# Linear attention and top-2 mixture-of-experts layer over eight batches

A Trainium2 kernel in raw Bass, and a series of changes to it. Each change is traced through the code, then its result is given.

The kernel pipelines eight batches of 1024 tokens: `step(f, par)` runs the attention front of batch `f` beside the shared-expert and routing work of batch `f - 1`. The pool engine scatters every token row twice into `slots_dram`, grouped by expert, and the kernel then walks 136 units of 128 slot rows through a ring of `QU = 4` buffers `xb`, `yb` and `yi`. In a unit TensorE transposes `xb`, VectorE copies the result to `xbT` in `x_copy`, the expert's gate, up and down products run, and the pool engine scatters `yb` into `routed_dram`. A last pass, `combine` on VectorE and `final` on ScalarE, weights the two routed rows of each token, normalises the sum and leaves it in `res`, which SP stores. The engines are ordered by hand-written semaphores, and VectorE orders its own dependent instructions with the `dve` count held in `base` and `n`.

## The inputs

The reference program's inputs, by name, type and shape:

~~~text
L0_attn_x: float32 [8, 1024, 128]
L0_attn_W_qkv: float32 [128, 384]
L0_attn_b_qkv: float32 [384]
L0_attn_W_proj: float32 [128, 128]
L0_attn_b_proj: float32 [128]
L0_ffn_ln_scale: float32 [128]
L0_ffn_ln_bias: float32 [128]
L0_ffn_gate_w: float32 [8, 128]
L0_ffn_Wg: float32 [8, 128, 256]
L0_ffn_Wu: float32 [8, 128, 256]
L0_ffn_Wd: float32 [8, 256, 128]
L0_ffn_sWg: float32 [128, 256]
L0_ffn_sWu: float32 [128, 256]
L0_ffn_sWd: float32 [256, 128]
~~~

## The kernel

This version passes the check below. Parts that the changes do not touch are left out, as marked.

~~~python
import concourse.bass as bass
from concourse import mybir
from contextlib import ExitStack
P = 128
E = 128
B, S = 8, 1024
NT = S // P
HEADS, D = 16, 8
INTER = 256
IC = INTER // P
NE = 8
TOK = B * S
CAP = TOK + P
ROW = E + 2
UNITS = 2 * TOK // P + NE
SLOTS = NE * CAP + NE * P
PADS = 2 * (NE * P + NE * P)
QU = 4
LN_EPS = 1e-5
EPS = 1e-5
SHIFT = 17
DVE_PAIR = 152
DVE_C = 32
KEEP = 2 * NT * E + 3 * NT
def program(nc, x, w_qkv, b_qkv, w_proj, b_proj, ln_scale, ln_bias, gate_w, wg, wu, wd, swg, swu, swd, out):
    f32, bf16, i32 = mybir.dt.float32, mybir.dt.bfloat16, mybir.dt.int32
    ALU, ACT, AX = mybir.AluOpType, mybir.ActivationFunctionType, mybir.AxisListType
# ... lines 28 to 30 left out
    slots_dram = nc.dram_tensor("slots_dram", (SLOTS, ROW), f32, kind="Internal").ap()
    routed_dram = nc.dram_tensor("routed_dram", (2 * TOK + PADS, E), f32, kind="Internal").ap()
    routed_v = routed_dram[0:2 * TOK, :].rearrange("(b p t) f -> b p (t f)", b=B, p=P)
    keep_dram = nc.dram_tensor("keep_dram", (B, P, KEEP), f32, kind="Internal").ap()
    ctx = ExitStack()
    with ctx:
        def sb(name, shape, dt=f32):
            return ctx.enter_context(nc.sbuf_tensor(name, shape, dt))
        def pb(name):
            return ctx.enter_context(nc.psum_tensor(name, [P, 512], f32))
        def sem(name):
            return ctx.enter_context(nc.semaphore(name))
# ... lines 43 to 118 left out
        slot_f = sb("slot_f", [P, 2 * NT])
        act_g = sb("act_g", [P, 2, INTER])
        hid = sb("hid", [P, 2, INTER])
        hidT = sb("hidT", [P, 2, INTER])
        xb = [sb(f"xb{i}", [P, ROW]) for i in range(QU)]
        xbT = sb("xbT", [P, 2, P])
        yb = [sb(f"yb{i}", [P, E]) for i in range(QU)]
        yi = [sb(f"yi{i}", [P, 1], i32) for i in range(QU)]
# ... lines 127 to 144 left out
        shift = sb("shift", [P, NT])
        bank_t = [pb("bank_t0"), pb("bank_t1")]
        bank_p = [pb("bank_p0"), pb("bank_p1")]
        bank_g = [pb("bank_g0"), pb("bank_g1")]
        bank_h = [pb("bank_h0"), pb("bank_h1")]
        w_loaded, sw_loaded, ew_loaded = sem("w_loaded"), sem("sw_loaded"), sem("ew_loaded")
        x_loaded = [sem("x_loaded0"), sem("x_loaded1")]
        consts = sem("consts")
        spare_in = sem("spare_in")
        setup = sem("setup")
        setup_ps = sem("setup_ps")
        attn_ps, xnT_ps, q_ps, kv_ps, sum_ps = sem("attn_ps"), sem("xnT_ps"), sem("q_ps"), sem("kv_ps"), sem("sum_ps")
        uT_ps, logit_ps, rank_ps = sem("uT_ps"), sem("logit_ps"), sem("rank_ps")
        gu_ps, ht_ps, y_ps, xbT_ps = sem("gu_ps"), sem("ht_ps"), sem("y_ps"), sem("xbT_ps")
        cnt_ps = sem("cnt_ps")
        xnT_sb, q_exp, kv_exp, uT_sb, r_done = sem("xnT_sb"), sem("q_exp"), sem("kv_exp"), sem("uT_sb"), sem("r_done")
        silu, ht_sb, y_sb = sem("silu"), sem("ht_sb"), sem("y_sb")
        out_add = sem("out_add")
        dve = sem("dve")
        dve_passed, pool_passed = sem("dve_passed"), sem("pool_passed")
        att_sb, pq_sb, pk_sb, kvm_sb, xn_sb, u_sb = sem("att_sb"), sem("pq_sb"), sem("pk_sb"), sem("kvm_sb"), sem("xn_sb"), sem("u_sb")
        x1_done = sem("x1_done")
        r_ready, oh_ready, slots_ready, keep_ready = sem("r_ready"), sem("oh_ready"), sem("slots_ready"), sem("keep_ready")
        hid_sb, xbT_sb, yi_sb = sem("hid_sb"), sem("xbT_sb"), sem("yi_sb")
        pads_ready, table_ready = sem("pads_ready"), sem("table_ready")
        res_ready = sem("res_ready")
        scattered = [sem("scattered0"), sem("scattered1")]
        kept = [sem("kept0"), sem("kept1")]
        pads_in = sem("pads_in")
        xb_in = [sem(f"xb_in{i}") for i in range(QU)]
        y_out = [sem(f"y_out{i}") for i in range(QU)]
        c_in = [sem("c_in0"), sem("c_in1")]
        stored = [sem("stored0"), sem("stored1")]
        def of(b, n, k=0):
            return b * n + k
        def is_int(b):
            return isinstance(b, int)
        def schedule(eng, step, back):
            step(1, 1)
            step(2, 0)
            with eng.Fori(0, (B - 4) // 2) as j:
                step(j * 2 + 3, 1)
                step(j * 2 + 4, 0)
            step(B - 1, 1)
            back(B - 1, 1)
        block = ctx.enter_context(nc.Block())
        @block.sync
        def _(sp):
            sp.dma_start(xin[0][:, :, :], x_v[0, :, :]).then_inc(x_loaded[0], 16)
            sp.dma_start(wqkv[:, :], w_qkv).then_inc(w_loaded, 16)
            for i in range(3):
                sp.dma_start(bias3[i:i + 1, :], b_qkv.rearrange("(a n) -> a n", a=1)).then_inc(w_loaded, 16)
            sp.dma_start(gate_t[:, :], gate_w.rearrange("e f -> f e"), allow_slow_non_contiguous=True).then_inc(w_loaded, 16)
            sp.dma_start(ln_sc[:, :], ln_scale.rearrange("(f a) -> f a", a=1)).then_inc(w_loaded, 16)
            sp.dma_start(ln_bi[:, :], ln_bias.rearrange("(f a) -> f a", a=1)).then_inc(w_loaded, 16)
            sp.dma_start(xin[1][:, :, :], x_v[1, :, :]).then_inc(x_loaded[1], 16)
            sp.dma_start(swgu[:, 0:INTER], swg).then_inc(sw_loaded, 16)
            sp.dma_start(swgu[:, INTER:2 * INTER], swu).then_inc(sw_loaded, 16)
            sp.dma_start(swdn[:, :].rearrange("p (c n) -> p c n", c=IC), swd.rearrange("(c p) n -> p c n", p=P)).then_inc(sw_loaded, 16)
            sp.dma_start(wgu[:, :, 0:INTER], wg.rearrange("e p n -> p e n")).then_inc(ew_loaded, 16)
            sp.dma_start(wgu[:, :, INTER:2 * INTER], wu.rearrange("e p n -> p e n")).then_inc(ew_loaded, 16)
            for e in range(NE):
                sp.dma_start(wdn[:, e, :].rearrange("p (c n) -> p c n", c=IC), wd[e, :, :].rearrange("(c p) n -> p c n", p=P)).then_inc(ew_loaded, 16)
            sp.wait_ge(consts, 1)
            sp.dma_start(slots_dram[NE * CAP:SLOTS, :].rearrange("(p e) n -> p (e n)", p=P),
                         spare_rows[:, :, :].rearrange("p e n -> p (e n)")).then_inc(spare_in, 16)
            def store(k, par):
                sp.wait_ge(keep_ready, of(k, 1, 1))
                sp.wait_ge(y_sb, of(k, NT, NT))
                sp.dma_start(keep_dram[ds(k, 1), :, :].rearrange("b p n -> (b p) n"), keep[par][:, :]).then_inc(kept[par], 16)
            def step(f, par):
                if not is_int(f) or f < B - 1:
                    sp.wait_ge(x1_done, f)
                    sp.dma_start(xin[1 - par][:, :, :], x_v[ds(f + 1, 1), :, :].rearrange("b p (t n) -> (b p) t n", t=NT)).then_inc(x_loaded[1 - par], 16)
                store(f - 1, 1 - par)
            schedule(sp, step, store)
            sp.wait_ge(table_ready, 1)
            sp.wait_ge(pads_in, 16 * NE)
            sp.wait_ge(spare_in, 16)
            for i in range(2):
                sp.wait_ge(scattered[i], 16 * 2 * NT * (B // 2))
            def load_unit(n, i):
                row = sp.value_load(unit_row[0:1, ds(n, 1)], min_val=0, max_val=SLOTS - P)
                sp.dma_start(xb[i][:, :], slots_dram[ds(row, P), :]).then_inc(xb_in[i], 16)
            for i in range(QU):
                load_unit(i, i)
            with sp.Fori(1, UNITS // QU) as j:
                for i in range(QU):
                    sp.wait_ge(xbT_ps, of(j, QU, i - QU + 1))
                    sp.wait_ge(yi_sb, of(j, QU, i - QU + 1))
                    load_unit(j * QU + i, i)
# ... lines 236 to 239 left out
            def load_c(b, par):
                sp.dma_start(keep[par][:, :], keep_dram[ds(b, 1), :, :].rearrange("b p n -> (b p) n")).then_inc(c_in[par], 16)
                sp.dma_start(yin[par][:, :, :, :].rearrange("p t k n -> p (t k n)"), routed_v[ds(b, 1), :, :].rearrange("b p n -> (b p) n")).then_inc(c_in[par], 16)
            def store_c(b, par):
                sp.wait_ge(out_add, of(b, NT, NT))
                sp.dma_start(out_v[ds(b, 1), :, :].rearrange("b p n -> (b p) n"), res[par][:, :, :].rearrange("p t n -> p (t n)")).then_inc(stored[par], 16)
            load_c(0, 0)
            load_c(1, 1)
            with sp.Fori(0, (B - 2) // 2) as j:
                for i in range(2):
                    store_c(j * 2 + i, i)
# ... lines 251 to 253 left out
            for i in range(2):
                sp.wait_ge(stored[i], 16 * (B // 2))
        @block.gpsimd
        def _(pool):
            g = nc.gpsimd
            n = [0]
            def link(ins):
                n[0] += 1
                ins.then_inc(setup, 1)
            link(g.memset(ident[:, :], 0.0))
            link(g.memset(ones[:, :], 1.0))
            link(g.memset(ones_bf[:, :], 1.0))
# ... lines 266 to 272 left out
            link(g.memset(total_bf[:, :], 0.0))
            link(g.iota(rank_of[:, :], [[-1, NE]], base=NE, channel_multiplier=0, allow_small_or_imprecise_dtypes=True))
            for e in range(NE):
                link(g.memset(region[:, e:e + 1], float(e * CAP)))
            link(g.iota(tok2[:, :].rearrange("p (b t) -> p b t", b=B), [[2 * S, B], [2, NT]], base=0, channel_multiplier=2 * NT, allow_small_or_imprecise_dtypes=True))
            link(g.iota(unit_no[:, :], [[1, UNITS]], base=0, channel_multiplier=0, allow_small_or_imprecise_dtypes=True))
            link(g.iota(part_no[:, :], [[0, NE]], base=0, channel_multiplier=1, allow_small_or_imprecise_dtypes=True))
            pool.wait_ge(setup, n[0])
            link(g.affine_select(out=ident[:, :], in_=ident[:, :], compare_op=ALU.not_equal, fill=1.0, base=0, pattern=[[-1, P]], channel_multiplier=1))
            link(g.affine_select(out=tri[:, :], in_=tri[:, :], compare_op=ALU.is_gt, fill=0.0, base=0, pattern=[[1, P]], channel_multiplier=-1))
            link(g.affine_select(out=lower8[:, :, :], in_=lower8[:, :, :], compare_op=ALU.is_ge, fill=0.0, base=0, pattern=[[1, NE], [-1, NE]], channel_multiplier=0))
            link(g.affine_select(out=head_mask[:, :], in_=head_mask[:, :], compare_op=ALU.is_ge, fill=0.0, base=0, pattern=[[-D, HEADS]], channel_multiplier=1))
            link(g.iota(pad_rows[:, :, E:E + 1], [[2 * P, NE], [0, 1]], base=2 * TOK, channel_multiplier=2, allow_small_or_imprecise_dtypes=True))
            link(g.iota(spare_rows[:, :, E:E + 1], [[2, NE], [0, 1]], base=2 * TOK + 2 * NE * P, channel_multiplier=2 * NE, allow_small_or_imprecise_dtypes=True))
            pool.wait_ge(setup, n[0])
            g.affine_select(out=head_mask[:, :], in_=head_mask[:, :], compare_op=ALU.is_ge, fill=0.0, base=D - 1, pattern=[[D, HEADS]], channel_multiplier=-1).then_inc(consts, 1)
            def scatter(k, par):
                pool.wait_ge(slots_ready, of(k, 1, 1))
                pool.sem_inc(pool_passed, 1)
                for t in range(NT):
                    for c in range(2):
                        g.indirect_dma_start(slots_dram, bass.IndirectOffsetOnAxis(ap=slot_i[par][:, c * NT + t:c * NT + t + 1], axis=0),
                                             u_row[par][:, t, :], None).then_inc(scattered[par], 16)
            scatter(0, 0)
            with pool.Fori(0, (B - 2) // 2) as j:
                scatter(j * 2 + 1, 1)
                scatter(j * 2 + 2, 0)
            scatter(B - 1, 1)
            pool.wait_ge(pads_ready, 1)
            for e in range(NE):
                g.indirect_dma_start(slots_dram, bass.IndirectOffsetOnAxis(ap=pad_i[:, e:e + 1], axis=0), pad_rows[:, e, :], None).then_inc(pads_in, 16)
            def scatter_y(n_, i):
                pool.wait_ge(y_sb, n_ + TOK // P + 1)
                pool.wait_ge(yi_sb, n_ + 1)
                pool.sem_inc(pool_passed, 1)
                g.indirect_dma_start(routed_dram, bass.IndirectOffsetOnAxis(ap=yi[i][:, 0:1], axis=0), yb[i][:, :], None).then_inc(y_out[i], 16)
            with pool.Fori(0, UNITS // QU) as j:
                for i in range(QU):
                    scatter_y(j * QU + i, i)
        @block.tensor
        def _(pe):
            mm = nc.tensor.matmul
            pe.wait_ge(consts, 1)
            pe.wait_ge(setup_ps, 1)
            mm(bank_h[0][:, 0:NE], ones[:, :], gate_s[:, :], start=True, stop=True)
            mm(bank_h[0][:, NE:2 * NE], ln_bi_w[:, :], gate_t[:, :], start=True, stop=True).then_inc(setup_ps, 1)
            def attn(k):
                pe.wait_ge(kvm_sb, of(k, 1, 1))
                pe.wait_ge(pq_sb, of(k, 2, 2))
                for i in range(4):
                    if i < 2:
                        pe.wait_ge(pk_sb, of(k, 4, 4))
                    else:
                        pe.wait_ge(att_sb, of(k, 4, i - 1))
                    for h in range(2):
                        t = 2 * i + h
                        last = mm(bank_p[i % 2][:, 256 * h:256 * h + E + HEADS], pqT[:, t * P:(t + 1) * P], kvm[:, :], start=True, stop=True)
                    last.then_inc(attn_ps, 1)
            def front(f):
                pe.wait_ge(xn_sb, of(f, 1, 1))
                for i in range(2):
                    if is_int(f) and f < 2:
                        if f == 1:
                            pe.wait_ge(kvm_sb, 1)
# ... lines 337 to 341 left out
                    for t in range(4 * i, 4 * i + 4):
                        last = nc.tensor.transpose(bank_t[i][:, (t % 4) * P:(t % 4 + 1) * P], xn[:, t, :], ident[:, :])
                    last.then_inc(xnT_ps, 1)
                for i in range(2):
                    pe.wait_ge(xnT_sb, of(f, 2, i + 1))
                    if not is_int(f) or f > 0:
                        pe.wait_ge(att_sb, of(f, 4, i - 1))
                    mm(bank_p[i][:, :], bias_bf[:, 0:E], ones_bf[:, :], start=True, stop=False)
# ... lines 350 to 366 left out
            def gate_up(n_, i, xT, w):
                if not is_int(n_) or n_ >= 2:
                    pe.wait_ge(hid_sb, n_ - 1)
                mm(bank_g[i][:, :], xT, w, start=True, stop=True).then_inc(gu_ps, 1)
            def hid_t(n_, i):
                pe.wait_ge(hid_sb, n_ + 1)
                if not is_int(n_) or n_ >= 2:
                    pe.wait_ge(ht_sb, n_ - 1)
                for c in range(IC):
                    last = nc.tensor.transpose(bank_h[i][:, c * P:(c + 1) * P], hid[:, i, c * P:(c + 1) * P], ident[:, :])
                last.then_inc(ht_ps, 1)
            def down(n_, i, w):
                pe.wait_ge(ht_sb, n_ + 1)
                if not is_int(n_) or n_ >= 2:
                    pe.wait_ge(y_sb, n_ - 1)
                for c in range(IC):
                    last = mm(bank_h[i][:, INTER:INTER + E], hidT[:, i, c * P:(c + 1) * P], w(c), start=c == 0, stop=c == IC - 1)
                last.then_inc(y_ps, 1)
            def back(k, par):
                for i in range(2):
                    pe.wait_ge(u_sb, of(k, 2, i + 1))
                    if not is_int(k) or k < B - 1:
                        if i == 0:
                            pe.wait_ge(kvm_sb, of(k, 1, 2))
                        else:
                            pe.wait_ge(xnT_sb, of(k, 2, 4))
                    else:
                        if i == 1:
                            pe.wait_ge(slots_ready, k)
                    for t in range(4 * i, 4 * i + 4):
                        last = nc.tensor.transpose(bank_t[i][:, (t % 4) * P:(t % 4 + 1) * P], u_row[par][:, t, 0:E], ident[:, :])
                    last.then_inc(uT_ps, 1)
                pe.wait_ge(uT_sb, of(k, 2, 2))
                for t in range(NT):
                    last = mm(bank_t[1][:, t * NE:(t + 1) * NE], uT[:, t * P:(t + 1) * P], gate_c[:, :], start=True, stop=True)
                last.then_inc(logit_ps, 1)
                for t in range(NT + 2):
                    n_ = k * NT + t
                    if t < NT:
                        gate_up(n_, t % 2, uT[:, t * P:(t + 1) * P], swgu[:, :])
                    if t >= 2:
                        down(n_ - 2, t % 2, lambda c: swdn[:, c * E:(c + 1) * E])
                    if 1 <= t <= NT:
                        hid_t(n_ - 1, (t - 1) % 2)
                    if t == 4:
                        pe.wait_ge(oh_ready, of(k, 1, 1))
                        o = bank_t[1]
                        oh = oh_bf[:, :, :].rearrange("p t e -> p (t e)")
                        mm(o[:, 64:128], tri[:, :], oh, start=True, stop=False)
                        for s in range(1, NT):
                            mm(o[:, 64 + s * NE:128], ones_bf[:, 0:P], oh[:, 0:(NT - s) * NE], start=False, stop=False)
                        mm(o[:, 64:128], ones_bf[:, 0:P], total_bf[:, :].unsqueeze(1).to_broadcast([P, NT, NE]), start=False, stop=True).then_inc(rank_ps, 1)
            def step(f, par):
                attn(f - 1)
                front(f)
                back(f - 1, 1 - par)
            def last_back(k, par):
                attn(k)
                back(k, par)
# ... lines 426 to 428 left out
            pe.wait_ge(sw_loaded, 16 * 3)
            schedule(pe, step, last_back)
            pe.wait_ge(oh_ready, B + 1)
            mm(bank_t[0][:, 0:NE], ones_bf[:, 0:P], total_bf[:, :], start=True, stop=True).then_inc(cnt_ps, 1)
            N0 = TOK // P
            pe.wait_ge(ew_loaded, 16 * (2 + NE))
            pe.wait_ge(table_ready, 1)
            def unit(j, i, first, final):
                n_ = j * QU + i
                e = pe.value_load(unit_e[0:1, ds(n_, 1)], min_val=0, max_val=NE - 1)
                pe.wait_ge(xbT_sb, n_ + 1)
                pe.wait_ge(hid_sb, n_ + N0 - 1)
                mm(bank_g[i % 2][:, :], xbT[:, i % 2, :], wgu[:, ds(e, 1), :].rearrange("p e n -> p (e n)"), start=True, stop=True).then_inc(gu_ps, 1)
                if not (final and i == QU - 1):
                    nx = (i + 1) % QU
                    pe.wait_ge(xb_in[nx], (j + (i + 1) // QU) * 16 + 16)
                    if not first or i >= 1:
                        pe.wait_ge(xbT_sb, n_)
                    nc.tensor.transpose(bank_t[nx % 2][:, 0:E], xb[nx][:, 0:E], ident[:, :]).then_inc(xbT_ps, 1)
                if not first or i >= 2:
                    routed_down(n_ - 2, i % 2)
                if not first or i >= 1:
                    hid_t(n_ + N0 - 1, (i + 1) % 2)
            def routed_down(n_, i):
                e = pe.value_load(unit_e[0:1, ds(n_, 1)], min_val=0, max_val=NE - 1)
                down(n_ + N0, i, lambda c: wdn[:, ds(e, 1), c * E:(c + 1) * E].rearrange("p e n -> p (e n)"))
            pe.wait_ge(xb_in[0], 16)
            nc.tensor.transpose(bank_t[0][:, 0:E], xb[0][:, 0:E], ident[:, :]).then_inc(xbT_ps, 1)
            NJ = UNITS // QU
            for i in range(QU):
                unit(0, i, True, False)
            with pe.Fori(1, NJ - 1) as j:
                for i in range(QU):
                    unit(j, i, False, False)
            for i in range(QU):
                unit(NJ - 1, i, False, True)
            routed_down(UNITS - 2, UNITS % 2)
            hid_t(UNITS - 1 + N0, (UNITS - 1) % 2)
            routed_down(UNITS - 1, (UNITS - 1) % 2)
        @block.scalar
        def _(act):
            A = nc.scalar.activation
            def front(f):
                for i in range(2):
                    act.wait_ge(xnT_ps, of(f, 2, i + 1))
                    A(xnT[:, i * 512:(i + 1) * 512], bank_t[i][:, :], ACT.Copy).then_inc(xnT_sb, 1)
                for i in range(2):
                    act.wait_ge(q_ps, of(f, 2, i + 1))
                    A(q_e[:, i, :], bank_p[i][:, :], ACT.Exp, bias=minus1[:, 0:1]).then_inc(q_exp, 1)
                for i in range(4):
                    act.wait_ge(kv_ps, of(f, 4, i + 1))
                    o = bank_p[i % 2][:, :].rearrange("p (h n) -> p h n", h=2)
                    A(v1[:, 2 * i:2 * i + 2, 0:E], o[:, :, E:2 * E], ACT.Copy)
                    A(k_e[:, i % 2, :, :], o[:, :, 0:E], ACT.Exp, bias=minus1[:, 0:1]).then_inc(kv_exp, 1)
            def silu_of(n_, i):
                act.wait_ge(gu_ps, n_ + 1)
                A(act_g[:, i, :], bank_g[i][:, 0:INTER], ACT.Silu).then_inc(silu, 1)
            def ht_of(n_, i):
                act.wait_ge(ht_ps, n_ + 1)
                A(hidT[:, i, :], bank_h[i][:, 0:INTER], ACT.Copy).then_inc(ht_sb, 1)
            def back(k, par):
                for i in range(2):
                    act.wait_ge(uT_ps, of(k, 2, i + 1))
                    A(uT[:, i * 512:(i + 1) * 512], bank_t[i][:, :], ACT.Copy).then_inc(uT_sb, 1)
                for t in range(NT + 2):
                    n_ = k * NT + t
                    if t < NT:
                        silu_of(n_, t % 2)
                    if t >= 2:
                        act.wait_ge(y_ps, n_ - 1)
                        A(keep[par][:, (NT + t - 2) * E:(NT + t - 1) * E], bank_h[t % 2][:, INTER:INTER + E], ACT.Copy).then_inc(y_sb, 1)
                    if 1 <= t <= NT:
                        ht_of(n_ - 1, (t - 1) % 2)
                act.wait_ge(r_ready, of(k, 1, 1))
                A(r_exp[:, :, :], r_in[:, :, :], ACT.Exp).then_inc(r_done, 1)
            def step(f, par):
                front(f)
                back(f - 1, 1 - par)
# ... lines 507 to 510 left out
            def unit(j, i, first):
                n_ = j * QU + i
                silu_of(n_ + N0, i % 2)
                if not first or i >= 2:
                    y_of(n_ - 2, (i - 2) % QU, j, first)
                if not first or i >= 1:
                    ht_of(n_ + N0 - 1, (i - 1) % 2)
            def y_of(n_, i, j, first):
                act.wait_ge(y_ps, n_ + N0 + 1)
                if not first:
                    act.wait_ge(y_out[i], (j - (1 if i >= 2 else 0)) * 16)
                A(yb[i][:, :], bank_h[i % 2][:, INTER:INTER + E], ACT.Copy).then_inc(y_sb, 1)
            for i in range(QU):
                unit(0, i, True)
            for i in range(QU):
# ... lines 526 to 528 left out
                ht_of(n_ + N0 - 1, (i - 1) % 2)
            with act.Fori(2, UNITS // QU) as j:
                for i in range(QU):
                    unit(j, i, False)
# ... lines 533 to 535 left out
            def final(b, par):
                for t in range(NT):
                    act.wait_ge(res_ready, of(b, NT, t + 1))
                    A(res[par][:, t, :], res[par][:, t, :], ACT.Identity, bias=shift[:, t:t + 1]).then_inc(out_add, 1)
            with act.Fori(0, B // 2) as j:
                final(j * 2, 0)
                final(j * 2 + 1, 1)
        @block.vector
        def _(dv):
            v = nc.vector
            base, n = [0], [0]
            def inc(ins):
                n[0] += 1
                ins.then_inc(dve, 1)
                return n[0]
            def wait(k=None):
                dv.wait_ge(dve, base[0] + (n[0] if k is None else k))
            def link(ins):
                inc(ins)
                wait()
            def rsqrt(dst, var, w, filler=()):
                it = iter(filler)
                def go(ins):
                    k = inc(ins)
                    for fn in it:
                        fn()
                        break
                    wait(k)
                go(v.tensor_scalar(dst.bitcast(i32), var.bitcast(i32), -0.5, float(0x5f3759df), ALU.mult, ALU.add))
                t = nt_[:, 0:w]
                for _ in range(3):
                    go(v.tensor_tensor(t, dst, dst, ALU.mult))
                    go(v.scalar_tensor_tensor(out=t, in0=t, scalar=-0.5, in1=var, op0=ALU.mult, op1=ALU.mult))
                    go(v.scalar_tensor_tensor(out=dst, in0=t, scalar=1.5, in1=dst, op0=ALU.add, op1=ALU.mult))
                for fn in it:
                    fn()
            def stats(src, st):
                for t in range(NT):
                    last = v.bn_stats(st[:, t, :], src(t))
                link(last)
            def aggr(st, mv):
                dv.sem_inc(dve_passed, 1)
                for t in range(NT):
                    last = v.bn_aggr(mv[:, t, :], st[:, t, :])
                link(last)
            minus_one = v.memset(minus1[:, :], -1.0)
            inc(minus_one)
            link(v.memset(bias_acc[:, :], 0.0))
            link(v.memset(bias_bf[:, :], 0.0))
            dv.wait_ge(consts, 1)
            dv.wait_ge(w_loaded, 16 * 7)
            link(v.tensor_scalar(bias3[0:3, 0:2 * E], bias3[0:3, 0:2 * E], 1.0, None, ALU.add))
            for i in range(3):
                link(v.tensor_copy(bias_part[0:3, :], bias3[0:3, :]))
                link(v.scalar_tensor_tensor(out=bias_acc[0:3, :], in0=bias_part[0:3, :], scalar=ident[0:3, i:i + 1], in1=bias_acc[0:3, :], op0=ALU.mult, op1=ALU.add))
                if i < 2:
                    link(v.tensor_tensor(bias3[0:3, :], bias3[0:3, :], bias_part[0:3, :], ALU.subtract))
# ... lines 593 to 595 left out
            dv.wait_ge(setup_ps, 2)
            v.tensor_copy(gate_b[:, :], bank_h[0][:, NE:2 * NE])
            v.scalar_tensor_tensor(out=gate_c[:, :], in0=bank_h[0][:, 0:NE], scalar=-1.0 / E, in1=gate_s[:, :], op0=ALU.mult, op1=ALU.add).then_inc(setup_ps, 1)
            def ln1(f, par, combined):
                xt = xin[par]
                dv.wait_ge(x_loaded[par], (f - par) * 8 + 16)
                stats(lambda t: xt[:, t, :], st_1)
                aggr(st_1, mv_1)
                link(v.tensor_scalar(ve[:, NT:2 * NT], mv_1[:, :, 1], LN_EPS, None, ALU.add))
                if not combined:
                    rsqrt(r_41[:, NT:2 * NT], ve[:, NT:2 * NT], NT)
            def xn_of(t, par, last=False):
                ins = v.tensor_scalar(xn[:, t, :], xin[par][:, t, :], mv_1[:, t, 0:1], r_41[:, NT + t:NT + t + 1], ALU.subtract, ALU.mult)
                if last:
                    ins.then_inc(xn_sb, 1)
            def phi_q(f, i):
                dv.wait_ge(q_exp, of(f, 2, i + 1))
                v.scalar_tensor_tensor(out=pqT[:, i * 512:(i + 1) * 512], in0=q_e[:, i, :], scalar=1.0, in1=bank_p[i][:, :],
                                       op0=ALU.min, op1=ALU.max).then_inc(pq_sb, 1)
            def phi_k(f, i):
                dv.wait_ge(kv_exp, of(f, 4, i + 1))
                v.scalar_tensor_tensor(out=pk[:, 2 * i:2 * i + 2, :], in0=k_e[:, i % 2, :, :], scalar=1.0,
                                       in1=bank_p[i % 2][:, :].rearrange("p (h n) -> p h n", h=2)[:, :, 0:E],
                                       op0=ALU.min, op1=ALU.max).then_inc(pk_sb, 1)
            def kv_mask(f):
                dv.wait_ge(sum_ps, of(f, 1, 1))
                v.tensor_tensor(kvm[:, 0:E].rearrange("p (h m) -> p h m", m=D), bank_t[0][:, 0:E].rearrange("p (h m) -> p h m", m=D),
                                head_mask[:, :].unsqueeze(2).to_broadcast([P, HEADS, D]), ALU.mult)
                v.tensor_scalar(kvm[:, E:E + HEADS], head_mask[:, :], bank_t[0][:, E:E + 1], None, ALU.mult).then_inc(kvm_sb, 1)
            def back(k, par, f):
                kp = keep[par]
# ... lines 627 to 677 left out
                def bc(a):
                    return a.unsqueeze(2).to_broadcast([P, NT, NE])
                def per_e(a):
                    return a.unsqueeze(1).to_broadcast([P, NT, NE])
                def lk(ins):
                    k_ = inc(ins)
                    count[0] += 1
                    if count[0] % 3 == 0:
                        for fn in units:
                            fn()
                            break
                    wait(k_)
# ... lines 690 to 711 left out
            def kept_at(k, par):
                return (k - par) * 8
            def scattered_at(k, par):
                return (k - par) * (8 * 2 * NT)
            def hidden(n_, i):
                dv.wait_ge(silu, n_ + 1)
                v.tensor_tensor(hid[:, i, :], act_g[:, i, :], bank_g[i][:, INTER:2 * INTER], ALU.mult).then_inc(hid_sb, 1)
            def back_end(k, par, rest):
                kp = keep[par]
                done = NT - len(rest)
                while done < 5:
                    rest.pop(0)()
                    done += 1
                dv.wait_ge(oh_ready, of(k, 1, 1))
                link(v.tensor_reduce(total_new[:, :], oh_bf[:, :, :].rearrange("p t e -> p e t"), AX.X, ALU.add))
                dv.wait_ge(rank_ps, of(k, 1, 1))
                inc(v.tensor_tensor(total[:, :], total[:, :], total_new[:, :], ALU.add))
                link(v.tensor_tensor(pos[:, :, :], bank_t[1][:, 64:128].rearrange("p (t e) -> p t e", e=NE), region[:, :].unsqueeze(1).to_broadcast([P, NT, NE]), ALU.add))
                inc(v.tensor_copy(total_bf[:, :], total[:, :]))
                inc(v.tensor_tensor(oh1[:, :, :], oh1[:, :, :], pos[:, :, :], ALU.mult))
                link(v.tensor_tensor(oh2[:, :, :], oh2[:, :, :], pos[:, :, :], ALU.mult))
                inc(v.tensor_reduce(slot_f[:, 0:NT], oh1[:, :, :], AX.X, ALU.add))
                link(v.tensor_reduce(slot_f[:, NT:2 * NT], oh2[:, :, :], AX.X, ALU.add))
                v.tensor_copy(slot_i[par][:, :], slot_f[:, :]).then_inc(slots_ready, 1)
                for fn in rest:
                    fn()
                dv.wait_ge(r_done, of(k, 1, 1))
                link(v.tensor_reduce(esum[:, :], r_exp[:, :, 0:NE], AX.X, ALU.add))
                link(v.scalar_tensor_tensor(out=den[:, :], in0=esum[:, :], scalar=EPS, in1=r_exp[:, :, NE], op0=ALU.mult, op1=ALU.add))
                link(v.tensor_scalar(den[:, :], den[:, :], 1.0, None, ALU.add))
                w0 = 2 * NT * E + NT
                link(v.reciprocal(kp[:, w0:w0 + NT], den[:, :]))
                v.tensor_tensor(kp[:, w0 + NT:w0 + 2 * NT], kp[:, w0:w0 + NT], r_exp[:, :, NE], ALU.mult).then_inc(keep_ready, 1)
            def step(f, par):
                back_end(f - 1, 1 - par, back(f - 1, 1 - par, f))
            ln1(0, 0, False)
            for t in range(NT):
                xn_of(t, 0, t == NT - 1)
            phi_q(0, 0)
            phi_q(0, 1)
            for i in range(4):
                phi_k(0, i)
            kv_mask(0)
            dv.wait_ge(xnT_ps, 2)
            ln1(1, 1, False)
            for t in range(NT):
                xn_of(t, 1, t == NT - 1)
            step(1, 1)
            step(2, 0)
            start = base[0] + n[0]
            LOOPS = (B - 4) // 2
            with dv.Fori(0, LOOPS) as j:
                base[0], n[0] = j * DVE_PAIR + start, 0
                step(j * 2 + 3, 1)
                step(j * 2 + 4, 0)
                assert n[0] == DVE_PAIR, f"DVE_PAIR = {n[0]}"
            base[0], n[0] = start + LOOPS * DVE_PAIR, 0
            step(B - 1, 1)
            back_end(B - 1, 1, back(B - 1, 1, None))
            dv.wait_ge(slots_ready, B)
            v.tensor_copy(total_bf[:, :], total[:, :]).then_inc(oh_ready, 1)
            dv.wait_ge(cnt_ps, 1)
            link(v.tensor_copy(cnt[:, :], bank_t[0][:, 0:NE]))
            inc(v.tensor_tensor(pad_f[:, :], cnt[:, :], region[:, :], ALU.add))
            link(v.tensor_scalar(tl_i[:, :], cnt[:, :], float(P - 1), None, ALU.add))
            inc(v.tensor_tensor(pad_f[:, :], pad_f[:, :], part_no[:, :], ALU.add))
            link(v.tensor_scalar(tl_s[:, :], tl_i[:, :], 7, None, ALU.arith_shift_right))
            v.tensor_copy(pad_i[:, :], pad_f[:, :]).then_inc(pads_ready, 1)
            link(v.tensor_copy(tl[:, :], tl_s[:, :]))
# ... lines 781 to 785 left out
            link(v.tensor_tensor(past[:, :, :], past[:, :, :], gain[:, :].unsqueeze(1).to_broadcast([P, UNITS, NE]), ALU.mult))
            link(v.tensor_reduce(pk_sum[:, :], past[:, :, :], AX.X, ALU.add))
            link(v.scalar_tensor_tensor(out=pk_i[:, :], in0=unit_no[:, :], scalar=float(P), in1=pk_sum[:, :], op0=ALU.mult, op1=ALU.add))
            inc(v.tensor_scalar(unit_row[:, :], pk_i[:, :], (1 << SHIFT) - 1, None, ALU.bitwise_and))
            link(v.tensor_scalar(unit_w[:, :], pk_i[:, :], SHIFT, None, ALU.arith_shift_right))
            inc(v.tensor_copy(unit_ef[:, :], unit_w[:, :]))
            v.tensor_scalar(unit_e[:, :], unit_w[:, :], float(NE - 1), None, ALU.min).then_inc(table_ready, 1)
            wait()
            N0 = TOK // P
            def x_copy(j, i, first):
                n_ = j * QU + i
                dv.wait_ge(xbT_ps, n_ + 1)
                v.tensor_copy(xbT[:, i % 2, :], bank_t[i % 2][:, 0:E]).then_inc(xbT_sb, 1)
                if not first:
                    dv.wait_ge(y_out[i], j * 16)
                v.tensor_scalar(yi[i][:, :], xb[i][:, E + 1:E + 2], unit_ef[:, ds(n_, 1)], xb[i][:, E:E + 1], ALU.not_equal, ALU.add).then_inc(yi_sb, 1)
            dv.wait_ge(xb_in[0], 16)
            x_copy(0, 0, True)
            for i in range(1, QU):
                x_copy(0, i, True)
                hidden(N0 + i - 1, (i - 1) % 2)
            with dv.Fori(1, UNITS // QU) as j:
                for i in range(QU):
                    x_copy(j, i, False)
                    hidden(j * QU + (i + N0 - 1), (i - 1) % 2)
            hidden(UNITS - 1 + N0, (UNITS - 1) % 2)
            def combine(b, par):
                kp = keep[par]
                w0 = 2 * NT * E + NT
                y = yin[par]
                dv.wait_ge(c_in[par], (b - par) * 16 + 32)
                for t in range(NT):
                    last = v.scalar_tensor_tensor(out=y[:, t, 0, :], in0=y[:, t, 0, :], scalar=kp[:, w0 + t:w0 + t + 1], in1=kp[:, (NT + t) * E:(NT + t + 1) * E], op0=ALU.mult, op1=ALU.add)
                link(last)
                for t in range(NT):
                    last = v.scalar_tensor_tensor(out=y[:, t, 0, :], in0=y[:, t, 1, :], scalar=kp[:, w0 + NT + t:w0 + NT + t + 1], in1=y[:, t, 0, :], op0=ALU.mult, op1=ALU.add)
                link(last)
                stats(lambda t: y[:, t, 0, :], st_a)
                aggr(st_a, mv_a)
                link(v.tensor_scalar(ve[:, 0:NT], mv_a[:, :, 1], LN_EPS, None, ALU.add))
                rsqrt(r_a[:, :], ve[:, 0:NT], NT)
                link(v.tensor_tensor(ve[:, 0:NT], mv_a[:, :, 0], r_a[:, :], ALU.mult))
                if not is_int(b) or b >= 1:
                    dv.wait_ge(out_add, of(b, NT))
                v.tensor_tensor(shift[:, :], kp[:, 2 * NT * E:2 * NT * E + NT], ve[:, 0:NT], ALU.subtract)
                if not is_int(b) or b >= 2:
                    dv.wait_ge(stored[par], (b - par) * 8)
                for t in range(NT):
                    v.scalar_tensor_tensor(out=res[par][:, t, :], in0=y[:, t, 0, :], scalar=r_a[:, t:t + 1], in1=kp[:, t * E:(t + 1) * E], op0=ALU.mult, op1=ALU.add).then_inc(res_ready, 1)
            combine(0, 0)
            combine(1, 1)
            start = base[0] + n[0]
            with dv.Fori(1, B // 2) as j:
                base[0], n[0] = (j - 1) * DVE_C + start, 0
                combine(j * 2, 0)
                combine(j * 2 + 1, 1)
                assert n[0] == DVE_C, f"DVE_C = {n[0]}"
_INS = ['L0_attn_x', 'L0_attn_W_qkv', 'L0_attn_b_qkv', 'L0_attn_W_proj', 'L0_attn_b_proj', 'L0_ffn_ln_scale',
        'L0_ffn_ln_bias', 'L0_ffn_gate_w', 'L0_ffn_Wg', 'L0_ffn_Wu', 'L0_ffn_Wd', 'L0_ffn_sWg', 'L0_ffn_sWu', 'L0_ffn_sWd']
def kernel(**inputs):
    import numpy as _np
    import concourse.bacc as _bacc
    from concourse import mybir as _mybir
    from concourse.bass_utils import run_bass_kernel_spmd as _run
    nc = _bacc.Bacc("TRN2", target_bir_lowering=False, num_devices=1)
    arrays, args = {}, []
    for name in _INS:
        a = _np.ascontiguousarray(inputs[name])
        arrays[f"in_{name}"] = a
        args.append(nc.dram_tensor(f"in_{name}", a.shape, _mybir.dt.from_np(a.dtype), kind="ExternalInput").ap())
    args.append(nc.dram_tensor("out_dram", (B, S, E), _mybir.dt.float32, kind="ExternalOutput").ap())
# ... lines 857 to 860 left out
~~~

## The check

Each version is built for the chip and then run in the instruction-level simulator with its race detector on. The run must end, and the outputs must be finite and agree with the reference within bounds. A version can fail by a data race (a PSUM bank conflict among them), a semaphore race, a deadlock, NaN or inf, wrong values, a read of memory that it has not written, or a refusal by the build. The simulator fills memory that was never written with NaN and refuses most reads of bytes that still belong to an earlier tile.

## Change 1, to the kernel above

~~~diff
--- before.py
+++ after.py
@@ -825,11 +825,9 @@
                 link(v.tensor_scalar(ve[:, 0:NT], mv_a[:, :, 1], LN_EPS, None, ALU.add))
                 rsqrt(r_a[:, :], ve[:, 0:NT], NT)
                 link(v.tensor_tensor(ve[:, 0:NT], mv_a[:, :, 0], r_a[:, :], ALU.mult))
-                if not is_int(b) or b >= 1:
-                    dv.wait_ge(out_add, of(b, NT))
+                dv.wait_ge(out_add, of(b, NT))
                 v.tensor_tensor(shift[:, :], kp[:, 2 * NT * E:2 * NT * E + NT], ve[:, 0:NT], ALU.subtract)
-                if not is_int(b) or b >= 2:
-                    dv.wait_ge(stored[par], (b - par) * 8)
+                dv.wait_ge(stored[par], (b - par) * 8)
                 for t in range(NT):
                     v.scalar_tensor_tensor(out=res[par][:, t, :], in0=y[:, t, 0, :], scalar=r_a[:, t:t + 1], in1=kp[:, t * E:(t + 1) * E], op0=ALU.mult, op1=ALU.add).then_inc(res_ready, 1)
             combine(0, 0)
~~~

The change drops the `is_int` guards in `combine`, so the waits on `out_add` and `stored[par]` are issued for every `b`, including the unrolled calls for 0 and 1. Two things are to be checked: whether each added wait asks for a count already reached or sure to be reached before `combine` must proceed, and whether the `dve` counts behind `base`, `n` and `DVE_C` still match the increments issued.

`of(b, NT)` is `b * NT + 0`, so `combine(0, 0)` now waits for `out_add` at 0, a count that holds from the start. For `b` = 1 the old guard `b >= 1` was true and the wait at 8 was already issued; `final` posts one `out_add` for each of the 8 `res_ready` increments that `combine(0, 0)` has put ahead of it. `stored[par]` is asked for `(b - par) * 8`, which is 0 for `b` = 0 with `par` = 0 and 0 for `b` = 1 with `par` = 1. Calls with a symbolic `b` issued both waits before. Every added wait therefore asks for zero and holds nobody.

`n[0]` rises only inside `inc`, and `dv.wait_ge` does not call it. One `combine` counts two links after its first two loops, one in `stats`, one in `aggr`, one for `ve`, 1 + 3 * 3 = 10 in `rsqrt` and one for the product, which makes 16. Two calls give 32, equal to `DVE_C`, and `start` after `combine(1, 1)` is unchanged.

Verdict: it passes the check.

Result: the version passed the check.

## Change 2, on top of change 1

~~~diff
--- before.py
+++ after.py
@@ -161,7 +161,6 @@
         silu, ht_sb, y_sb = sem("silu"), sem("ht_sb"), sem("y_sb")
         out_add = sem("out_add")
         dve = sem("dve")
-        dve_passed, pool_passed = sem("dve_passed"), sem("pool_passed")
         att_sb, pq_sb, pk_sb, kvm_sb, xn_sb, u_sb = sem("att_sb"), sem("pq_sb"), sem("pk_sb"), sem("kvm_sb"), sem("xn_sb"), sem("u_sb")
         x1_done = sem("x1_done")
         r_ready, oh_ready, slots_ready, keep_ready = sem("r_ready"), sem("oh_ready"), sem("slots_ready"), sem("keep_ready")
@@ -181,11 +180,9 @@
             return isinstance(b, int)
         def schedule(eng, step, back):
             step(1, 1)
-            step(2, 0)
-            with eng.Fori(0, (B - 4) // 2) as j:
+            with eng.Fori(0, (B - 2) // 2) as j:
+                step(j * 2 + 2, 0)
                 step(j * 2 + 3, 1)
-                step(j * 2 + 4, 0)
-            step(B - 1, 1)
             back(B - 1, 1)
         block = ctx.enter_context(nc.Block())
         @block.sync
@@ -217,7 +214,13 @@
                     sp.wait_ge(x1_done, f)
                     sp.dma_start(xin[1 - par][:, :, :], x_v[ds(f + 1, 1), :, :].rearrange("b p (t n) -> (b p) t n", t=NT)).then_inc(x_loaded[1 - par], 16)
                 store(f - 1, 1 - par)
-            schedule(sp, step, store)
+            step(1, 1)
+            with sp.Fori(0, (B - 4) // 2) as j:
+                step(j * 2 + 2, 0)
+                step(j * 2 + 3, 1)
+            step(B - 2, 0)
+            step(B - 1, 1)
+            store(B - 1, 1)
             sp.wait_ge(table_ready, 1)
             sp.wait_ge(pads_in, 16 * NE)
             sp.wait_ge(spare_in, 16)
@@ -288,7 +291,6 @@
             g.affine_select(out=head_mask[:, :], in_=head_mask[:, :], compare_op=ALU.is_ge, fill=0.0, base=D - 1, pattern=[[D, HEADS]], channel_multiplier=-1).then_inc(consts, 1)
             def scatter(k, par):
                 pool.wait_ge(slots_ready, of(k, 1, 1))
-                pool.sem_inc(pool_passed, 1)
                 for t in range(NT):
                     for c in range(2):
                         g.indirect_dma_start(slots_dram, bass.IndirectOffsetOnAxis(ap=slot_i[par][:, c * NT + t:c * NT + t + 1], axis=0),
@@ -304,7 +306,6 @@
             def scatter_y(n_, i):
                 pool.wait_ge(y_sb, n_ + TOK // P + 1)
                 pool.wait_ge(yi_sb, n_ + 1)
-                pool.sem_inc(pool_passed, 1)
                 g.indirect_dma_start(routed_dram, bass.IndirectOffsetOnAxis(ap=yi[i][:, 0:1], axis=0), yb[i][:, :], None).then_inc(y_out[i], 16)
             with pool.Fori(0, UNITS // QU) as j:
                 for i in range(QU):
@@ -444,7 +445,7 @@
                     pe.wait_ge(xb_in[nx], (j + (i + 1) // QU) * 16 + 16)
                     if not first or i >= 1:
                         pe.wait_ge(xbT_sb, n_)
-                    nc.tensor.transpose(bank_t[nx % 2][:, 0:E], xb[nx][:, 0:E], ident[:, :]).then_inc(xbT_ps, 1)
+                    nc.tensor.transpose(bank_h[nx % 2][:, INTER + E:INTER + 2 * E], xb[nx][:, 0:E], ident[:, :]).then_inc(xbT_ps, 1)
                 if not first or i >= 2:
                     routed_down(n_ - 2, i % 2)
                 if not first or i >= 1:
@@ -453,7 +454,7 @@
                 e = pe.value_load(unit_e[0:1, ds(n_, 1)], min_val=0, max_val=NE - 1)
                 down(n_ + N0, i, lambda c: wdn[:, ds(e, 1), c * E:(c + 1) * E].rearrange("p e n -> p (e n)"))
             pe.wait_ge(xb_in[0], 16)
-            nc.tensor.transpose(bank_t[0][:, 0:E], xb[0][:, 0:E], ident[:, :]).then_inc(xbT_ps, 1)
+            nc.tensor.transpose(bank_h[0][:, INTER + E:INTER + 2 * E], xb[0][:, 0:E], ident[:, :]).then_inc(xbT_ps, 1)
             NJ = UNITS // QU
             for i in range(QU):
                 unit(0, i, True, False)
@@ -574,7 +575,6 @@
                     last = v.bn_stats(st[:, t, :], src(t))
                 link(last)
             def aggr(st, mv):
-                dv.sem_inc(dve_passed, 1)
                 for t in range(NT):
                     last = v.bn_aggr(mv[:, t, :], st[:, t, :])
                 link(last)
@@ -757,15 +757,16 @@
             for t in range(NT):
                 xn_of(t, 1, t == NT - 1)
             step(1, 1)
-            step(2, 0)
             start = base[0] + n[0]
+            PAIR = DVE_PAIR
             LOOPS = (B - 4) // 2
             with dv.Fori(0, LOOPS) as j:
-                base[0], n[0] = j * DVE_PAIR + start, 0
+                base[0], n[0] = j * PAIR + start, 0
+                step(j * 2 + 2, 0)
                 step(j * 2 + 3, 1)
-                step(j * 2 + 4, 0)
-                assert n[0] == DVE_PAIR, f"DVE_PAIR = {n[0]}"
-            base[0], n[0] = start + LOOPS * DVE_PAIR, 0
+                assert n[0] == PAIR, f"DVE_PAIR = {n[0]}"
+            base[0], n[0] = start + LOOPS * PAIR, 0
+            step(B - 2, 0)
             step(B - 1, 1)
             back_end(B - 1, 1, back(B - 1, 1, None))
             dv.wait_ge(slots_ready, B)
@@ -795,7 +796,7 @@
             def x_copy(j, i, first):
                 n_ = j * QU + i
                 dv.wait_ge(xbT_ps, n_ + 1)
-                v.tensor_copy(xbT[:, i % 2, :], bank_t[i % 2][:, 0:E]).then_inc(xbT_sb, 1)
+                v.tensor_copy(xbT[:, i % 2, :], bank_h[i % 2][:, INTER + E:INTER + 2 * E]).then_inc(xbT_sb, 1)
                 if not first:
                     dv.wait_ge(y_out[i], j * 16)
                 v.tensor_scalar(yi[i][:, :], xb[i][:, E + 1:E + 2], unit_ef[:, ds(n_, 1)], xb[i][:, E:E + 1], ALU.not_equal, ALU.add).then_inc(yi_sb, 1)
~~~

The change removes `dve_passed` and `pool_passed`, regroups the batch loops so that they start at step 2, and moves the `xb` transposes and the `x_copy` read from `bank_t` to `bank_h`. Two things are to be checked: whether `bank_h` columns `INTER + E:INTER + 2 * E` stay intact and free of conflict from transpose to `x_copy`, and whether every regrouped step keeps its wait counts and `DVE_PAIR`.

`bank_h[0]` is 512 fp32 columns, one whole PSUM bank. `hid_t` writes columns 0:256, `down` writes 256:384 and the moved transpose 384:512, so the bytes of the transpose stay intact. In `unit(0, 1)` PE transposes `xb[2]` into `bank_h[0]` and raises `xbT_ps` to 3. It then issues `hid_t(64, 0)`, two transposes into `bank_h[0]`, held only by `hid_sb` at 65 and `ht_sb` at 63.

On VectorE `x_copy(0, 1)` is followed by `hidden(64, 0)`, which raises `hid_sb` to 65, and then by `x_copy(0, 2)`, which waits for `xbT_ps` at 3 and reads `bank_h[0]`. That wait covers PE only up to the transpose of `xb[2]`. With both released, `hid_t` writes the bank while `x_copy` reads it, and no line orders the two. In the Trainium skill, "PSUM — Partial Sum Buffer" makes this a collision per bank and quadrant, disjoint columns included.

The regrouped VectorE loop still emits one even and one odd symbolic step per trip, the same 152, and no printed wait names the removed semaphores. The race in the unit phase decides.

Verdict: it fails with a data race.

Result: the version failed with a data race.

~~~text
PsumBankConflict: PSUM bank conflict (core 0): DVE READ(bank_h0) and the earlier PE WRITE(bank_h0) both use PSUM bank 6, partitions 0-31, and nothing orders them: the earlier instruction is PE instruction #882 and engine DVE is only synchronized with PE instructions through #880. Two engines may not access one 2048-byte PSUM bank within the same 32-partition quadrant at the same time, reads included and whether or not their bytes overlap (here partitions 0-127 on PE and 0-127 on DVE): the bank is one single-ported RAM per partition and the hardware does not arbitrate. On trn2 the NEFF runs to completion and NRT reports TRAINIUM_NC_ERROR_TYPE_PSUM_COLLISION (NRT_EXEC_COMPLETED_WITH_ERR, code 1004), a colliding read can return corrupted data and a colliding Activation or DVE write is mostly dropped; measured for every pairing of a PE write, an Activation read or write and a DVE read or write in one block, clean across quadrants and across banks. Order the two with a semaphore wait, or put them on different banks. (neuron-cc's scheduler fences such pairs, in a pass concourse does not run; Tile serializes the accesses to each PSUM bank.)
[cut]
~~~

## Change 3, to the kernel above

~~~diff
--- before.py
+++ after.py
@@ -453,7 +453,7 @@
                 e = pe.value_load(unit_e[0:1, ds(n_, 1)], min_val=0, max_val=NE - 1)
                 down(n_ + N0, i, lambda c: wdn[:, ds(e, 1), c * E:(c + 1) * E].rearrange("p e n -> p (e n)"))
             pe.wait_ge(xb_in[0], 16)
-            nc.tensor.transpose(bank_t[0][:, 0:E], xb[0][:, 0:E], ident[:, :]).then_inc(xbT_ps, 1)
+            nc.tensor.transpose(bank_h[0][:, INTER + E:INTER + 2 * E], xb[0][:, 0:E], ident[:, :]).then_inc(xbT_ps, 1)
             NJ = UNITS // QU
             for i in range(QU):
                 unit(0, i, True, False)
~~~

The change sends the first `xb[0]` transpose, issued before the unit loop, to `bank_h[0]` columns `INTER + E:INTER + 2 * E` in place of `bank_t[0]`. Two things are to be checked: whether those columns of `bank_h[0]` are free when the transpose writes them, and whether `x_copy` for unit 0 reads the place where that transpose left its result.

In `bank_h[0]`, `hid_t` uses columns 0:256 and `down` uses 256:384, and no printed line reads 384:512. The transpose waits for `xb_in[0]`, whose load SP issues only after its last `store` has waited for `y_sb` at 64, so ScalarE's copies of the shared tiles' down results from that bank are over. The columns are free and the write is harmless.

`x_copy(0, 0, True)` waits for `xbT_ps` at 1, which the moved transpose still raises, and then copies `bank_t[0][:, 0:E]` to `xbT[:, 0, :]`. The last PE writes there are older. `back(B - 1, 1)` left the transposed `u_row` tile 0 of batch 7 in columns 0:128, and the `cnt_ps` matmul overwrote columns 0:8 with expert counts. The next write, the transpose of `xb[2]`, waits for `xbT_sb` at 1 and so comes after the copy.

Unit 0 therefore multiplies stale, finite data by its expert's weights, while `yi[0]` still takes the proper row indices from `xb[0]`. The 128 rows of unit 0 are scattered into `routed_dram` with results for the wrong input, and `combine` adds them to their tokens. The output values are wrong.

Verdict: it gives wrong values.

Result: the version gave wrong values.

~~~text
output 0 (8, 1024, 128): relative error 4.693e-02 (under 2e-2 is asked for); farthest at (0, 56, 59): 3.2789502143859863 for -1.151474952697754
~~~
